# A change to a kernel

A Trainium2 kernel in Tile for eight cores. Each change is traced through the code before it is run; then its result is given, and at the end why.

## The reference

~~~python
import numpy as np
import jax
import jax.numpy as jnp
def _softmax(x, axis=-1):
    return jax.nn.softmax(x, axis=axis)
def _gelu(x):
    return jax.nn.gelu(x, approximate=True)
def _silu(x):
    return jax.nn.silu(x)
def _sigmoid(x):
    return jax.nn.sigmoid(x)
def _layernorm(x, axis=-1, eps=1e-05):
    m = jnp.mean(x, axis=axis, keepdims=True)
    v = jnp.var(x, axis=axis, keepdims=True)
    return (x - m) / jnp.sqrt(v + eps)
def _scatter_add(tgt, idx, src, axis=0):
    return tgt.at[idx].add(src)
def _segment_sum(src, seg, n):
    return jax.ops.segment_sum(src, seg, n)
kernel_name = 'mk_adj_preln_d2_adj_r2_4a18cd'
def setup_float32(seed: int=0):
    np.random.seed(seed)
    _w = jnp.asarray
    def _rec_inputs():
        import jax
        import jax.numpy as jnp
        _gk = jax.random.key(0)
        x = -0.0005207 + 1.001 * jax.random.normal(jax.random.fold_in(_gk, 1), (2048, 256), jnp.float32)
        _w = (1.0 + jnp.arange(2048, dtype=jnp.float32)) ** (-0.5)
        _w = _w / _w.mean()
        _pij = jnp.clip(0.0078125 * _w[:, None] * _w[None, :], 0.0, 1.0)
        _a = jax.random.uniform(jax.random.fold_in(_gk, 2), (2048, 2048)) < _pij
        _af = _a.astype(jnp.float32)
        adj = _af
        return (x, adj)
    x, adj = _rec_inputs()
    def _L0_gnn_setup():
        import jax, jax.numpy as jnp
        import numpy as np
        N = 2048
        INPUT_DIM = 256
        KEY_DIM = 64
        OUT_DIM = 256
        N_HEADS = 8
        IDENTITY_BIAS = 0.01
        MASK_VAL = 1e+16
        def _xavier(key, shape, gain=np.sqrt(2.0)):
            std = gain * np.sqrt(2.0 / (shape[-2] + shape[-1]))
            return jax.random.normal(key, shape, dtype=jnp.float32) * np.float32(std)
        key = jax.random.key(0)
        kx, ka, kk, kq, kv, ko = jax.random.split(key, 6)
        node_matrix = jax.random.normal(kx, (N, INPUT_DIM), dtype=jnp.float32)
        adjacency_matrix = jax.random.bernoulli(ka, 0.01, (N, N)).astype(jnp.float32)
        Wks = _xavier(kk, (N_HEADS, INPUT_DIM, KEY_DIM))
        Wqs = _xavier(kq, (N_HEADS, INPUT_DIM, KEY_DIM))
        Wvs = _xavier(kv, (N_HEADS, INPUT_DIM, KEY_DIM))
        Wo = _xavier(ko, (N_HEADS, KEY_DIM, OUT_DIM))
        return {'node_matrix': node_matrix, 'adjacency_matrix': adjacency_matrix, 'Wks': Wks, 'Wqs': Wqs, 'Wvs': Wvs, 'Wo': Wo}
    _L0_gnn_all = _L0_gnn_setup()
    _L0_gnn_in = {k: v for k, v in _L0_gnn_all.items() if k in ('Wks', 'Wqs', 'Wvs', 'Wo')}
    del _L0_gnn_all
    def _L1_gnn_setup():
        import jax, jax.numpy as jnp
        import numpy as np
        EPS = 1e-08
        key = jax.random.key(0)
        k1, k2, k3, k4 = jax.random.split(key, 4)
        N, IN, OUT = (4096, 256, 256)
        x = jax.random.normal(k1, (N, IN), dtype=jnp.float32)
        adj = jax.random.uniform(k2, (N, N), dtype=jnp.float32)
        W = jax.random.normal(k3, (OUT, IN), dtype=jnp.float32) * (1.0 / np.sqrt(IN))
        b = jax.random.normal(k4, (OUT,), dtype=jnp.float32) * 0.01
        return {'x': x, 'adj': adj, 'W': W, 'b': b}
    _L1_gnn_all = _L1_gnn_setup()
    _L1_gnn_in = {k: v for k, v in _L1_gnn_all.items() if k in ('W', 'b')}
    del _L1_gnn_all
    return {'x': x, 'adj': adj, 'L0_gnn_Wks': _L0_gnn_in['Wks'], 'L0_gnn_Wqs': _L0_gnn_in['Wqs'], 'L0_gnn_Wvs': _L0_gnn_in['Wvs'], 'L0_gnn_Wo': _L0_gnn_in['Wo'], 'L1_gnn_W': _L1_gnn_in['W'], 'L1_gnn_b': _L1_gnn_in['b']}
def reference_float32(x, adj, L0_gnn_Wks, L0_gnn_Wqs, L0_gnn_Wvs, L0_gnn_Wo, L1_gnn_W, L1_gnn_b):
    import jax
    import jax.numpy as jnp
    def _L0_gnn_ref(node_matrix, adjacency_matrix, Wks, Wqs, Wvs, Wo):
        import jax, jax.numpy as jnp
        import numpy as np
        N = 2048
        INPUT_DIM = 256
        KEY_DIM = 64
        OUT_DIM = 256
        N_HEADS = 8
        IDENTITY_BIAS = 0.01
        MASK_VAL = 1e+16
        def _xavier(key, shape, gain=np.sqrt(2.0)):
            std = gain * np.sqrt(2.0 / (shape[-2] + shape[-1]))
            return jax.random.normal(key, shape, dtype=jnp.float32) * np.float32(std)
        n = node_matrix.shape[0]
        kd = Wks.shape[-1]
        eye = jnp.eye(n, dtype=node_matrix.dtype)
        adj = jnp.maximum(adjacency_matrix, eye)
        q = jnp.einsum('nd,hdk->hnk', node_matrix, Wqs)
        k = jnp.einsum('nd,hdk->hnk', node_matrix, Wks)
        v = jnp.einsum('nd,hdk->hnk', node_matrix, Wvs)
        scores = jnp.einsum('hqk,hmk->hqm', q, k) * kd ** (-0.5)
        scores = scores + IDENTITY_BIAS * eye - MASK_VAL * (1.0 - adj)
        att = jax.nn.softmax(scores, axis=-1)
        return jnp.einsum('hqm,hmk,hko->qo', att, v, Wo)
    def _L1_gnn_ref(x, adj, W, b):
        import jax, jax.numpy as jnp
        import numpy as np
        EPS = 1e-08
        deg = adj.sum(axis=1)
        dis = (deg + EPS) ** (-0.5)
        a_norm = dis[:, None] * adj * dis[None, :]
        h = a_norm @ x
        return h @ W.T + b
    h = jnp.maximum(_layernorm(x, axis=-1), 0.0)
    x = x + _L0_gnn_ref(h, adj, L0_gnn_Wks, L0_gnn_Wqs, L0_gnn_Wvs, L0_gnn_Wo)
    h = jnp.maximum(_layernorm(x, axis=-1), 0.0)
    x = x + _L1_gnn_ref(h, adj, L1_gnn_W, L1_gnn_b)
    return x
_drawn_inputs = setup_float32
def setup_float32(seed=0):
    import zlib
    import numpy as np
    out = dict(_drawn_inputs(seed))
    spreads = {}
    factors = {'L1_gnn_b': 8.0}
    for name, (base, spread) in spreads.items():
        noise = np.random.default_rng([zlib.crc32(name.encode()), seed]).standard_normal(out[name].shape)
        drawn = base * np.exp(spread * noise) if base else spread * noise
        out[name] = jnp.asarray(drawn.astype(out[name].dtype))
    for name, factor in factors.items():
        out[name] = (out[name] * factor).astype(out[name].dtype)
    return out
def setup_inputs():
    return {k: jnp.asarray(v).astype(jnp.bfloat16) for k, v in setup_float32(0).items()}
def reference(**inputs):
    out = reference_float32(**{k: v.astype(jnp.float32) for k, v in inputs.items()})
    return jax.tree.map(lambda v: v.astype(jnp.bfloat16), out)
~~~

## The kernel

This version passes the check below.

~~~python
import math
import concourse.bass as bass
from concourse import mybir
BF = mybir.dt.bfloat16
F32 = mybir.dt.float32
ACT = mybir.ActivationFunctionType
ALU = mybir.AluOpType
GROUPS = [list(range(8))]
N, D, H, KD = 2048, 256, 8, 64
ROWS = 256
NP = 4
VW = KD + 1
POOL_MASKS = (6, 9, 12, 15, 18, 21, 24)
VC = 2 * 2 * VW
def input_shard_spec():
    rows = ("core_a", "core_b", "hbm")
    return {"x": (rows, None), "adj": (rows, None)}
def kernel(tc, ins, outs):
    nc = tc.nc
    out = outs[0]
    x_d, adj_d = ins["x"], ins["adj"]
    wk_d, wq_d, wv_d, wo_d = (ins["L0_gnn_" + k] for k in ("Wks", "Wqs", "Wvs", "Wo"))
    w_d, b_d = ins["L1_gnn_W"], ins["L1_gnn_b"]
    pid = nc.vector.partition_id()
    nc.scalar.preload_act_table_set("natural_log_exp_and_others")
    with (
        tc.sbuf_pool(name="const", bufs=1) as cp,
        tc.sbuf_pool(name="work", bufs=3) as wp,
        tc.psum_pool(name="psum", bufs=1) as pp,
    ):
        kr = [cp.tile([128, 8, ROWS], BF, name=f"kr{i}") for i in range(NP)]
        vr = [cp.tile([128, 8, VC], BF, name=f"vr{i}") for i in range(NP)]
        hr = [cp.tile([128, 8, D + 2], BF, name=f"hr{i}") for i in range(2)]
        recs = cp.tile([128, 2, NP, 2], F32, name="recs")
        ones = cp.tile([128, 1], BF, name="ones")
        half = cp.tile([128, 1], F32, name="half")
        orr = [cp.tile([128, 8, D], BF, name=f"orr{i}") for i in range(2)]
        shared = [*kr, *vr, *hr, *orr]
        x_sb = cp.tile([128, 2, D], BF, name="x_sb")
        wl = {nm: cp.tile([128, H, 2 * KD], BF, name="w" + nm) for nm in "kqv"}
        lnd = cp.tile([128, 4], F32, name="lnd")
        wl2 = {nm: cp.tile([128, 2, 2 * KD], BF, name="w2" + nm) for nm in "kq"}
        wr = {nm: [cp.tile([128, 2, n], BF, name=f"r{nm}{n}") for n in (128, 384)] for nm in "kq"}
        adj_sb = [cp.tile([128, N], BF, name=f"adj{t}") for t in range(2)]
        wo_sb = cp.tile([128, NP, D], BF, name="wo_sb")
        w_sb = cp.tile([128, 2, D], BF, name="w_sb")
        b_sb = cp.tile([128, D], BF, name="b_sb")
        ident = cp.tile([128, 128], BF, name="ident")
        eyeb = cp.tile([128, 128], BF, name="eyeb")
        eps = cp.tile([128, 2], F32, name="eps")
        ks = [cp.tile([128, ROWS], BF, name=f"ks{i}") for i in range(NP)]
        vs = cp.tile([128, NP, 2, 2, VW], BF, name="vs")
        qz = [cp.tile([128, 2, 2, 128], BF, name=f"qz{c}") for c in range(NP)]
        hn = cp.tile([128, 2, D], BF, name="hn")
        hT = [cp.tile([128, 2, 128], BF, name=f"hT{t}") for t in range(2)]
        AT = [cp.tile([128, 16, 128], BF, name=f"AT{t}") for t in range(2)]
        raw = cp.tile([128, 2, 128], BF, name="raw")
        delta = cp.tile([128, 2, 128], BF, name="delta")
        minus = cp.tile([128, 1], BF, name="minus")
        deg = cp.tile([128, 2], F32, name="deg")
        dis = cp.tile([128, 2], F32, name="dis")
        wT = cp.tile([128, 2, D], BF, name="wT")
        xb = cp.tile([128, 2, D], F32, name="xb")
        gT = cp.tile([128, 2, 2, 128], BF, name="gT")
        def load_w(nm, src, eng, h0, h1):
            dst = wl2[nm] if h1 == 2 else wl[nm]
            eng.dma_start(out=dst[:, 0:h1 - h0, :], in_=src[h0:h1, :, :].rearrange("h (p i) k -> p h (i k)", i=2))
        def reorder_w(nm, part, eng):
            src, n = ((wl2[nm], 2), (wl[nm], 6))[part]
            eng.tensor_copy(out=wr[nm][part][:].rearrange("p i (h k) -> p h i k", h=n),
                            in_=src[:, 0:n, :].rearrange("p h (i k) -> p h i k", i=2))
        def load_adj(t):
            nc.sync.dma_start(out=adj_sb[t][:], in_=adj_d[t * 128:(t + 1) * 128, :])
        def hold(t):
            nc.gpsimd.memset(t, 0.0)
        def layernorm_stats(src, name):
            st = wp.tile([128, 6], F32, name="st" + name)
            nc.vector.bn_stats(st[:], src)
            mv = wp.tile([128, 2], F32, name="mv" + name)
            nc.vector.bn_aggr(mv[:], st[:])
            return mv
        def rsqrt(dst, src, eps_ap):
            ln = wp.tile(list(src.shape), F32, name="ln")
            nc.scalar.activation(ln[:], src, ACT.Ln, bias=eps_ap)
            nc.scalar.activation(dst, ln[:], ACT.Exp, scale=-0.5)
        def slow_rows(t, gather):
            bias = wp.tile([128, N], F32, name="slow_bias", bufs=1)
            adjm = wp.tile([128, N], BF, name="slow_adj", bufs=1)
            nc.vector.tensor_copy(out=adjm[:], in_=adj_sb[t][:])
            own = bass.ds(pid * ROWS + t * 128, 128)
            nc.vector.tensor_tensor(out=adjm[:, own], in0=adjm[:, own], in1=ident[:], op=ALU.max)
            nc.vector.tensor_scalar(out=bias[:], in0=adjm[:], scalar1=-1.0, scalar2=1e16, op0=ALU.add, op1=ALU.mult)
            eye = wp.tile([128, 128], F32, name="slow_eye", bufs=1)
            nc.vector.tensor_scalar_mul(out=eye[:], in0=ident[:], scalar1=0.01)
            nc.vector.tensor_tensor(out=bias[:, own], in0=bias[:, own], in1=eye[:], op=ALU.add)
            x1 = pp.tile([128, D], F32, name="slow_x1", tag="tr")
            nc.tensor.matmul(x1[:], ident[:], x_sb[:, t, :], start=True, stop=False)
            for c in range(NP):
                att = wp.tile([128, 2, KD], BF, name="slow_att")
                for hh in range(2):
                    S = wp.tile([128, N], F32, name="slow_s", bufs=1)
                    for j in range(4):
                        ps = pp.tile([128, 512], F32, name="slow_sc", tag="sc", bufs=3)
                        nc.tensor.matmul(ps[:], qz[c][:, t, hh, :], kr[c][:, 2 * j:2 * j + 2, :].rearrange("p r q -> p (r q)"), start=True, stop=True)
                        cols = slice(512 * j, 512 * j + 512)
                        nc.vector.scalar_tensor_tensor(out=S[:, cols], in0=ps[:], scalar=KD ** -0.5, in1=bias[:, cols],
                                                       op0=ALU.mult, op1=ALU.add)
                    top = wp.tile([128, 1], F32, name="slow_top")
                    nc.vector.tensor_reduce(out=top[:], in_=S[:], axis=mybir.AxisListType.X, op=ALU.max)
                    neg = wp.tile([128, 1], F32, name="slow_neg")
                    nc.vector.tensor_scalar_mul(out=neg[:], in0=top[:], scalar1=-1.0)
                    p = wp.tile([128, N], BF, name="slow_p", bufs=1)
                    nc.scalar.activation(p[:], S[:], ACT.Exp, bias=neg[:])
                    pT = wp.tile([128, 16, 128], BF, name="slow_pt", bufs=1)
                    for g in range(2):
                        tp = pp.tile([128, 8, 128], BF, name="slow_tp", tag="sc", bufs=3)
                        for k in range(8):
                            nc.tensor.transpose(tp[:, k, :], p[:, (8 * g + k) * 128:(8 * g + k + 1) * 128], ident[:])
                        nc.vector.tensor_copy(out=pT[:, 8 * g:8 * g + 8, :], in_=tp[:])
                    a = pp.tile([128, VW], F32, name="slow_av", tag="av")
                    for kt in range(16):
                        o = ((kt % 2) * 2 + hh) * VW
                        nc.tensor.matmul(a[:], pT[:, kt, :], vr[c][:, kt // 2, o:o + VW], start=kt == 0, stop=kt == 15)
                    rec = wp.tile([128, 1], F32, name="slow_rec")
                    nc.vector.reciprocal(rec[:], a[:, KD:VW])
                    nc.vector.tensor_scalar_mul(out=att[:, hh, :], in0=a[:, 0:KD], scalar1=rec[:])
                tp = pp.tile([128, 128], BF, name="slow_atp", tag="sc", bufs=3)
                nc.tensor.transpose(tp[:], att[:].rearrange("p h k -> p (h k)"), ident[:])
                attT = wp.tile([128, 128], BF, name="slow_attT")
                nc.vector.tensor_copy(out=attT[:], in_=tp[:])
                nc.tensor.matmul(x1[:], attT[:], wo_sb[:, c, :], start=False, stop=c == 3)
            mv = layernorm_stats(x1[:], "s")
            ln = wp.tile([128, 1], F32, name="slow_ln")
            nc.scalar.activation(ln[:], mv[:, 1:2], ACT.Ln, bias=eps[:, 0:1])
            sc = wp.tile([128, 1], F32, name="slow_rs")
            nc.scalar.activation(sc[:], ln[:], ACT.Exp, scale=-0.5, bias=lnd[:, 2 + t:3 + t])
            xm = wp.tile([128, D], F32, name="slow_xm")
            nc.vector.tensor_scalar(out=xm[:], in0=x1[:], scalar1=mv[:, 0:1], scalar2=0.0, op0=ALU.subtract, op1=ALU.max)
            h1 = wp.tile([128, D + 2], BF, name="slow_h1")
            nc.vector.memset(h1[:, D:D + 2], 0.0)
            nc.vector.tensor_scalar_mul(out=h1[:, 0:D], in0=xm[:], scalar1=sc[:])
            gather(hr[t], h1[:])
            nc.vector.tensor_tensor(out=xb[:, t, :], in0=x1[:], in1=b_sb[:], op=ALU.add)
        with (
            tc.collective(replica_groups=GROUPS, shared_outs=[t[:] for t in shared], sems=len(shared)) as cc,
            tc.manual_schedule(),
        ):
            sem = {id(t): s for t, s in zip(shared, cc.sems)}
            def gather(dst, src):
                inc = cc.remote_dma_broadcast_einops(dst[:], src, remote_sem=sem[id(dst)], repeat="R p f -> S p R f")
                cc.wait_inc(sem[id(dst)], inc, acquire=[dst[:]])
            def warm_up(n, src, tag):
                ps = pp.tile([128, 128], F32, name="warm", tag=tag, bufs=3 if tag == "sc" else 1)
                for _ in range(n):
                    nc.tensor.matmul(ps[:], src, src, start=True, stop=True)
            nc.sync.dma_start(out=x_sb[:], in_=x_d[:, :].rearrange("(t p) d -> p t d", p=128))
            load_w("k", wk_d, nc.scalar, 0, 2)
            load_w("q", wq_d, nc.scalar, 0, 2)
            load_adj(0)
            load_w("k", wk_d, nc.sync, 2, 8)
            load_w("v", wv_d, nc.scalar, 0, 8)
            nc.gpsimd.memset(ones[:], 1.0)
            nc.gpsimd.memset(half[:], -0.5)
            nc.gpsimd.memset(minus[:], -1.0)
            nc.vector.memset(eps[:, 0:1], 1e-5)
            nc.vector.memset(eps[:, 1:2], 1e-8)
            nc.gpsimd.memset(ident[:], 0.0)
            nc.gpsimd.affine_select(out=ident[:], in_=ident[:], compare_op=ALU.not_equal, fill=1.0, base=0,
                                    pattern=[[-1, 128]], channel_multiplier=1)
            nc.vector.memset(qz[0][:], 0.0)
            nc.gpsimd.memset(vs[:], 1.0)
            for c in range(1, NP):
                nc.gpsimd.memset(qz[c][:], 0.0)
            nc.gpsimd.tensor_scalar(out=eyeb[:], in0=ident[:], scalar1=math.exp(0.01), scalar2=0.0, op0=ALU.mult, op1=ALU.add)
            mvs = [layernorm_stats(x_sb[:, t, :], f"a{t}") for t in range(2)]
            rss = []
            for t in range(2):
                rs = wp.tile([128, 1], F32, name=f"rs{t}")
                rsqrt(rs[:], mvs[t][:, 1:2], eps[:, 0:1])
                rss.append(rs)
            for t in range(2):
                nc.vector.tensor_scalar(out=hn[:, t, :], in0=x_sb[:, t, :], scalar1=mvs[t][:, 0:1], scalar2=rss[t][:],
                                        op0=ALU.subtract, op1=ALU.mult)
            reorder_w("k", 0, nc.vector)
            warm_up(30, qz[0][:, 0, 0, :], "sc")
            for t in range(2):
                hp = pp.tile([128, 2, 128], BF, name="hp", tag="sc", bufs=3)
                for i in range(2):
                    nc.tensor.transpose(hp[:, i, :], hn[:, t, i::2], ident[:])
                nc.vector.tensor_scalar_max(out=hT[t][:], in0=hp[:], scalar1=0.0)
            def project(nm, c):
                ps = pp.tile([128, ROWS], F32, name="pj" + nm, tag="av" if nm == "k" else "tr")
                for t in range(2):
                    for i in range(2):
                        nc.tensor.matmul(ps[:, t * 128:(t + 1) * 128], wr[nm][c > 0][:, i, max(c - 1, 0) * 128:max(c, 1) * 128],
                                         hT[t][:, i, :], start=i == 0, stop=i == 1)
                return ps
            def project_k(c, eng):
                ps = project("k", c)
                if eng is nc.scalar:
                    eng.copy(ks[c][:], ps[:])
                else:
                    eng.tensor_copy(out=ks[c][:], in_=ps[:])
            def project_q(c):
                ps = project("q", c)
                for hh in range(2):
                    r = slice(hh * 64, hh * 64 + 64)
                    nc.vector.tensor_copy(out=qz[c][r, :, hh, :], in_=ps[r, :].rearrange("p (t q) -> p t q", t=2))
            def transpose_adj(t, k0, n, tag, eng):
                ps = pp.tile([128, n, 128], BF, name="tp", tag=tag, bufs=3 if tag == "sc" else 1)
                for k in range(n):
                    nc.tensor.transpose(ps[:, k, :], adj_sb[t][:, (k0 + k) * 128:(k0 + k + 1) * 128], ident[:])
                dst = AT[t][:, k0:k0 + n, :]
                if eng is nc.scalar:
                    eng.copy(dst, ps[:])
                else:
                    eng.tensor_copy(out=dst, in_=ps[:])
            def diagonal(t):
                return AT[t][:, bass.ds(pid * 2 + t, 1), :]
            def patch_adj(t):
                nc.vector.tensor_copy(out=raw[:, t:t + 1, :], in_=diagonal(t))
                nc.vector.tensor_tensor(out=diagonal(t), in0=raw[:, t:t + 1, :], in1=eyeb[:].unsqueeze(1), op=ALU.max)
            def project_v(t, tag):
                ps = pp.tile([128, H, KD], F32, name="vp", tag=tag, bufs=3)
                for i in range(2):
                    nc.tensor.matmul(ps[:], hT[t][:, i, :], wl["v"][:, :, i * KD:(i + 1) * KD],
                                     start=i == 0, stop=i == 1)
                return ps
            def store_v(ps, t, eng):
                dst, src = vs[:, :, t, :, 0:KD], ps[:].rearrange("p (c h) k -> p c h k", c=NP)
                if eng is nc.scalar:
                    eng.copy(dst, src)
                else:
                    eng.tensor_copy(out=dst, in_=src)
            def send_v(c):
                gather(vr[c], vs[:, c, :, :, :].rearrange("p t h w -> p (t h w)"))
            def send_k(c):
                gather(kr[c], ks[c][:])
            def count_degrees(t):
                nc.vector.tensor_tensor(out=delta[:, t:t + 1, :], in0=diagonal(t), in1=raw[:, t:t + 1, :], op=ALU.subtract)
                ps = pp.tile([128, 1], F32, name="dg", tag="tr")
                for kt in range(16):
                    nc.tensor.matmul(ps[:], AT[t][:, kt, :], ones[:], start=kt == 0, stop=False)
                nc.tensor.matmul(ps[:], delta[:, t, :], minus[:], start=False, stop=True)
                nc.vector.tensor_copy(out=deg[:, t:t + 1], in_=ps[:])
            reorder_w("q", 0, nc.vector)
            project_k(0, nc.scalar)
            send_k(0)
            hold(wl["q"][0:1, 0, 0:1])
            load_w("q", wq_d, nc.sync, 2, 8)
            transpose_adj(0, 0, 8, "sc", nc.scalar)
            reorder_w("k", 1, nc.vector)
            project_q(0)
            transpose_adj(0, 8, 8, "sc", nc.vector)
            project_k(1, nc.scalar)
            project_k(2, nc.scalar)
            store_v(project_v(0, "sc"), 0, nc.scalar)
            vp1 = project_v(1, "sc")
            patch_adj(0)
            store_v(vp1, 1, nc.vector)
            send_k(1)
            send_v(0)
            send_v(1)
            send_k(2)
            steps = [(t, c, g) for t in range(2) for c in range(NP) for g in range(4)]
            P, av, atT, wo = {}, {}, {}, {}
            def pieces(s):
                return [slice(0, 4)] if s < 31 else [slice(0, 2), slice(2, 4)]
            def scores(s):
                t, c, g = steps[s]
                ps = pp.tile([128, 4, 2, 128], F32, name="sc", tag="sc", bufs=3)
                for k in range(4):
                    kt = 4 * g + k
                    nc.tensor.matmul(ps[:, k, :, :], kr[c][:, kt // 2, (kt % 2) * 128:(kt % 2) * 128 + 128], qz[c][:, t, :, :],
                                     start=True, stop=True)
                p = wp.tile([128, 4, 2, 128], BF, name="p", bufs=11)
                for k in pieces(s):
                    nc.scalar.activation(p[:, k], ps[:, k], ACT.Exp, scale=KD ** -0.5)
                P[s] = p
            def mask(s):
                t, c, g = steps[s]
                p = P[s]
                m = AT[t][:, 4 * g:4 * g + 4, :].unsqueeze(2).broadcast_to([128, 4, 2, 128])
                for k in pieces(s):
                    eng = nc.gpsimd if s in POOL_MASKS else nc.vector
                    eng.tensor_tensor(out=p[:, k], in0=p[:, k], in1=m[:, k], op=ALU.mult)
            def values(s):
                t, c, g = steps[s]
                p = P.pop(s)
                if g == 0:
                    av[t, c] = pp.tile([128, 2, VW], F32, name="av", tag="av")
                a = av[t, c]
                for k in range(4):
                    kt = 4 * g + k
                    for hh in range(2):
                        o = ((kt % 2) * 2 + hh) * VW
                        nc.tensor.matmul(a[:, hh, :], p[:, k, hh, :], vr[c][:, kt // 2, o:o + VW],
                                         start=kt == 0 and hh == 0, stop=kt == 15, skip_group_check=True)
            def normalise(t, c):
                a = av.pop((t, c))
                rec = recs[:, t, c, :].unsqueeze(2)
                nc.vector.reciprocal(rec, a[:, :, KD:VW])
                att = wp.tile([128, 2, KD], BF, name="att")
                nc.vector.tensor_tensor(out=att[:], in0=a[:, :, 0:KD], in1=rec.broadcast_to([128, 2, KD]), op=ALU.mult)
                atT[t, c] = att
            def transpose_att(t, c):
                last = t == 1 and c == 3
                tp = pp.tile([128, 128], BF, name="atp", tag="sc" if last else "tr", bufs=3 if last else 1)
                nc.tensor.transpose(tp[:], atT[t, c][:].rearrange("p h k -> p (h k)"), ident[:])
                attT = wp.tile([128, 128], BF, name="attT", bufs=5)
                nc.vector.tensor_copy(out=attT[:], in_=tp[:])
                atT[t, c] = attT
            def project_out(t, cs):
                if t not in wo:
                    wo[t] = pp.tile([128, D], F32, name="wo", tag="tr")
                    if t == 1:
                        nc.tensor.matmul(wo[t][:], ident[:], x_sb[:, t, :], start=True, stop=False)
                for c in cs:
                    nc.tensor.matmul(wo[t][:], atT[t, c][:], wo_sb[:, c, :], start=t == 0 and c == 0, stop=c == 3)
                if t == 0:
                    x1 = wp.tile([128, D], F32, name="x1")
                    nc.vector.tensor_tensor(out=x1[:], in0=wo[t][:], in1=x_sb[:, t, :], op=ALU.add)
                    wo[t] = x1
            row = {}
            def row_stats(t):
                row[t] = layernorm_stats(wo[t][:], "b")
            def row_scale(t):
                mv = row[t]
                sc = wp.tile([128, 1], F32, name="sc1")
                if t == 0:
                    ve = wp.tile([128, 1], F32, name="ve")
                    nc.gpsimd.tensor_tensor(out=ve[:], in0=mv[:, 1:2], in1=eps[:, 0:1], op=ALU.add)
                    nc.gpsimd.tensor_tensor(out=ve[:], in0=ve[:], in1=half[:], op=ALU.pow)
                    nc.gpsimd.tensor_tensor(out=sc[:], in0=ve[:], in1=dis[:, 0:1], op=ALU.mult)
                else:
                    ln = wp.tile([128, 1], F32, name="lnv")
                    nc.scalar.activation(ln[:], mv[:, 1:2], ACT.Ln, bias=eps[:, 0:1])
                    nc.scalar.activation(sc[:], ln[:], ACT.Exp, scale=-0.5, bias=lnd[:, 2 + t:3 + t])
                xm = wp.tile([128, D], F32, name="xm")
                nc.vector.tensor_scalar(out=xm[:], in0=wo[t][:], scalar1=mv[:, 0:1], scalar2=0.0, op0=ALU.subtract, op1=ALU.max)
                h1 = wp.tile([128, D + 2], BF, name="h1")
                nc.vector.memset(h1[:, D + 1:D + 2], 0.0)
                low = wp.tile([128, 8], F32, name="low")
                rec = recs[:, t, :, :].rearrange("p c h -> p (c h)")
                nc.vector.tensor_scalar(out=low[:], in0=rec, scalar1=1e20, scalar2=None, op0=ALU.is_lt)
                good = wp.tile([128, 8], F32, name="good")
                nc.vector.scalar_tensor_tensor(out=good[:], in0=rec, scalar=1e-30, in1=low[:], op0=ALU.is_gt, op1=ALU.mult,
                                               accum_out=h1[:, D:D + 1])
                row[t] = xm, sc, h1
            def row_send(t):
                xm, sc, h1 = row[t]
                nc.vector.tensor_scalar_mul(out=h1[:, 0:D], in0=xm[:], scalar1=sc[:])
                gather(hr[t], h1[:])
                nc.vector.tensor_copy(out=diagonal(t), in_=raw[:, t:t + 1, :])
                (nc.vector if t else nc.gpsimd).tensor_tensor(out=xb[:, t, :], in0=wo[t][:], in1=b_sb[:], op=ALU.add)
            def degree_scales():
                nc.gpsimd.tensor_tensor(out=lnd[:, 0:2], in0=deg[:], in1=eps[:, 1:2].broadcast_to([128, 2]), op=ALU.add)
                nc.gpsimd.tensor_tensor(out=dis[:], in0=lnd[:, 0:2], in1=half[:].broadcast_to([128, 2]), op=ALU.pow)
            def log_scales():
                nc.scalar.activation(lnd[:, 2:4], dis[:], ACT.Ln)
            G = {}
            def spread(kh, it, Rs):
                if it not in G:
                    G[it] = pp.tile([128, 2, 128], F32, name="gps", tag="sc", bufs=3)
                for R in Rs:
                    for d in range(2):
                        nc.tensor.matmul(G[it][:, d, :], hr[kh][:, R, d * 128:(d + 1) * 128], AT[it][:, 2 * R + kh, :],
                                         start=kh == 0 and R == 0 and d == 0, stop=kh == 1 and R == 7,
                                         skip_group_check=True)
            def transpose_w():
                ps = pp.tile([128, 2, D], BF, name="wtp", tag="av")
                for o in range(2):
                    for d in range(2):
                        nc.tensor.transpose(ps[:, d, o * 128:(o + 1) * 128], w_sb[:, o, d * 128:(d + 1) * 128], ident[:])
                nc.vector.tensor_copy(out=wT[:], in_=ps[:])
            extra = {}
            def at(s, *fns):
                extra.setdefault(s, []).extend(fns)
            def load_adj1():
                hold(adj_sb[1][0:1, 0:1])
                load_adj(1)
            def late_loads():
                hold(wo_sb[0:1, 0, 0:1])
                nc.sync.dma_start(out=wo_sb[:], in_=wo_d[:, :, :].rearrange("(c h2) k o -> (h2 k) c o", h2=2))
                hold(w_sb[0:1, 0, 0:1])
                nc.sync.dma_start(out=w_sb[:], in_=w_d[:, :].rearrange("(t p) d -> p t d", p=128))
                hold(b_sb[0:1, 0:1])
                nc.sync.dma_start(out=b_sb[:], in_=b_d[:].unsqueeze(0).broadcast_to([128, D]))
            at(0, lambda: reorder_w("q", 1, nc.vector), load_adj1)
            at(2, lambda: project_q(1))
            at(2, lambda: project_k(3, nc.vector))
            at(2, lambda: send_k(3), lambda: send_v(2), lambda: send_v(3), late_loads)
            at(3, lambda: project_q(2))
            at(4, lambda: project_q(3))
            for j in range(4):
                at(12 + j, lambda j=j: transpose_adj(1, 4 * j, 4, "tr", nc.vector))
            at(16, lambda: patch_adj(1))
            at(5, lambda: count_degrees(0))
            at(17, lambda: count_degrees(1))
            at(18, degree_scales)
            at(33, log_scales)
            def when(s):
                n = s + (7 if s < 4 else 6 if s < 8 else 5 if s < 24 else 4 if s < 28 else 3 if s < 31 else 2)
                return n + 1 if s % 4 == 0 and 0 < s < 28 else n + (s == 28)
            order = {}
            for s in range(32):
                order.setdefault(when(s), []).append(s)
            last = max(order)
            for t in range(2):
                for c in range(NP):
                    e = when(16 * t + 4 * c + 3)
                    at(e, lambda t=t, c=c: normalise(t, c))
                    if t == 1 and c == 3:
                        at(e, lambda: transpose_att(1, 3), lambda: project_out(1, [3]), lambda: row_stats(1), lambda: row_scale(1),
                           lambda: row_send(1))
                        continue
                    at(e + 1, lambda t=t, c=c: transpose_att(t, c))
                    if c == 2 and t == 1:
                        at(e + 2, lambda t=t: project_out(t, [0, 1, 2]))
                    if c == 3:
                        at(e + 2, lambda t=t: project_out(t, [0, 1, 2, 3]))
                        at(e + 3, lambda t=t: row_stats(t), lambda t=t: row_scale(t))
                        at(e + 5, lambda t=t: row_send(t))
            for s in range(last + 1):
                if s < 32:
                    scores(s)
                if 2 <= s < 34:
                    mask(s - 2)
                for v in order.get(s, ()):
                    values(v)
                for f in extra.get(s, ()):
                    f()
            transpose_w()
            for it in range(2):
                spread(0, it, range(8))
            warm_up(14, ident[:], "av")
            def drain(t, sums):
                nc.vector.tensor_copy(out=gT[:, t, :, :], in_=sums)
            def finish(t, w_tag, send):
                ops = pp.tile([128, D], F32, name="ops", tag=w_tag, bufs=1)
                for d in range(2):
                    nc.tensor.matmul(ops[:], gT[:, t, d, :], wT[:, d, :], start=d == 0, stop=d == 1)
                ob = wp.tile([128, D], BF, name="ob")
                nc.vector.scalar_tensor_tensor(out=ob[:], in0=ops[:], scalar=dis[:, t:t + 1], in1=xb[:, t, :],
                                               op0=ALU.mult, op1=ALU.add)
                send(orr[t], ob[:])
            def store(t, eng):
                eng.dma_start(out=out[:, :].rearrange("(r t p) d -> t p r d", t=2, p=128)[t], in_=orr[t][:])
            spread(1, 0, range(8))
            drain(0, G[0][:])
            spread(1, 1, range(5))
            finish(0, "av", gather)
            spread(1, 1, range(5, 8))
            drain(1, G[1][:])
            finish(1, "tr", gather)
            for t in range(2):
                store(t, nc.sync)
            cnt = pp.tile([128, 8], F32, name="cnt", tag="av")
            for t in range(2):
                nc.tensor.matmul(cnt[0:1, :], ones[:], hr[t][:, :, D], start=t == 0, stop=t == 1)
            total = wp.tile([1, 1], F32, name="total")
            nc.vector.tensor_reduce(out=total[:], in_=cnt[0:1, :], axis=mybir.AxisListType.X, op=ALU.add)
            bad = wp.tile([1, 1], mybir.dt.int32, name="bad")
            nc.vector.tensor_scalar(out=bad[:], in0=total[:], scalar1=8.0 * N - 0.5, scalar2=None, op0=ALU.is_lt)
        ET = mybir.EngineType
        flag = nc.values_load(bad[0:1, 0:1], engines=(ET.PE, ET.DVE, ET.Activation, ET.Pool, ET.SP), min_val=0, max_val=1)
        with tc.If(flag != 0, preferred_fallthrough_block=False):
            with tc.collective(replica_groups=GROUPS, shared_outs=[t[:] for t in (*hr, *orr)], sems=4) as cc:
                sem = {id(t): q for t, q in zip((*hr, *orr), cc.sems)}
                def gather(dst, src):
                    inc = cc.remote_dma_broadcast_einops(dst[:], src, remote_sem=sem[id(dst)], repeat="R p f -> S p R f")
                    cc.wait_inc(sem[id(dst)], inc, acquire=[dst[:]])
                for t in range(2):
                    slow_rows(t, gather)
                gs = pp.tile([128, 2, 2, 128], F32, name="gps", tag="sc", bufs=3)
                for it in range(2):
                    for kh in range(2):
                        for R in range(8):
                            for d in range(2):
                                nc.tensor.matmul(gs[:, it, d, :], hr[kh][:, R, d * 128:(d + 1) * 128], AT[it][:, 2 * R + kh, :],
                                                 start=it == 0 and kh == 0 and R == 0 and d == 0, stop=kh == 1 and R == 7,
                                                 skip_group_check=True)
                for t in range(2):
                    drain(t, gs[:, t, :, :])
                    finish(t, "av", gather)
                    store(t, nc.scalar)
~~~

## The check

Each version is built for the chip and then run in the instruction-level simulator with its race detector on. The run must end, and the outputs must be finite and agree with the reference within bounds. A version can fail by a data race, a semaphore race, a deadlock, NaN or inf, wrong values, a read of memory that it has not written, or a refusal by the build. The simulator fills memory that was never written with NaN and refuses most reads of bytes that still belong to an earlier tile. Tile gives a tile its slot at its first write; tiles of one tag take their slots in the order in which the code first writes them, while other ready work may be reordered; a deadlock over slots is found when the kernel is built.

## Change 1, to the kernel above

~~~diff
--- before.py
+++ after.py
@@ -10,7 +10,7 @@
 ROWS = 256
 NP = 4
 VW = KD + 1
-POOL_MASKS = (6, 9, 12, 15, 18, 21, 24)
+POOL_MASKS = (6, 9, 11, 14, 17, 20, 23)
 VC = 2 * 2 * VW
 def input_shard_spec():
     rows = ("core_a", "core_b", "hbm")
@@ -189,7 +189,7 @@
                     nc.tensor.transpose(hp[:, i, :], hn[:, t, i::2], ident[:])
                 nc.vector.tensor_scalar_max(out=hT[t][:], in0=hp[:], scalar1=0.0)
             def project(nm, c):
-                ps = pp.tile([128, ROWS], F32, name="pj" + nm, tag="av" if nm == "k" else "tr")
+                ps = pp.tile([128, ROWS], F32, name="pj" + nm, tag="av" if nm == "k" or c == 2 else "tr")
                 for t in range(2):
                     for i in range(2):
                         nc.tensor.matmul(ps[:, t * 128:(t + 1) * 128], wr[nm][c > 0][:, i, max(c - 1, 0) * 128:max(c, 1) * 128],
@@ -206,20 +206,24 @@
                 for hh in range(2):
                     r = slice(hh * 64, hh * 64 + 64)
                     nc.vector.tensor_copy(out=qz[c][r, :, hh, :], in_=ps[r, :].rearrange("p (t q) -> p t q", t=2))
-            def transpose_adj(t, k0, n, tag, eng):
-                ps = pp.tile([128, n, 128], BF, name="tp", tag=tag, bufs=3 if tag == "sc" else 1)
+            def transpose_adj(t, k0, n, eng, pieces=1):
+                ps = pp.tile([128, n, 128], BF, name="tp", tag="sc", bufs=3)
                 for k in range(n):
                     nc.tensor.transpose(ps[:, k, :], adj_sb[t][:, (k0 + k) * 128:(k0 + k + 1) * 128], ident[:])
-                dst = AT[t][:, k0:k0 + n, :]
-                if eng is nc.scalar:
-                    eng.copy(dst, ps[:])
-                else:
-                    eng.tensor_copy(out=dst, in_=ps[:])
+                m = n // pieces
+                for j in range(pieces):
+                    dst, src = AT[t][:, k0 + j * m:k0 + (j + 1) * m, :], ps[:, j * m:(j + 1) * m, :]
+                    if eng is nc.scalar:
+                        eng.copy(dst, src)
+                    else:
+                        eng.tensor_copy(out=dst, in_=src)
             def diagonal(t):
                 return AT[t][:, bass.ds(pid * 2 + t, 1), :]
             def patch_adj(t):
                 nc.vector.tensor_copy(out=raw[:, t:t + 1, :], in_=diagonal(t))
                 nc.vector.tensor_tensor(out=diagonal(t), in0=raw[:, t:t + 1, :], in1=eyeb[:].unsqueeze(1), op=ALU.max)
+            def patch_delta(t):
+                nc.vector.tensor_tensor(out=delta[:, t:t + 1, :], in0=diagonal(t), in1=raw[:, t:t + 1, :], op=ALU.subtract)
             def project_v(t, tag):
                 ps = pp.tile([128, H, KD], F32, name="vp", tag=tag, bufs=3)
                 for i in range(2):
@@ -237,7 +241,6 @@
             def send_k(c):
                 gather(kr[c], ks[c][:])
             def count_degrees(t):
-                nc.vector.tensor_tensor(out=delta[:, t:t + 1, :], in0=diagonal(t), in1=raw[:, t:t + 1, :], op=ALU.subtract)
                 ps = pp.tile([128, 1], F32, name="dg", tag="tr")
                 for kt in range(16):
                     nc.tensor.matmul(ps[:], AT[t][:, kt, :], ones[:], start=kt == 0, stop=False)
@@ -248,10 +251,10 @@
             send_k(0)
             hold(wl["q"][0:1, 0, 0:1])
             load_w("q", wq_d, nc.sync, 2, 8)
-            transpose_adj(0, 0, 8, "sc", nc.scalar)
+            transpose_adj(0, 0, 8, nc.scalar)
             reorder_w("k", 1, nc.vector)
             project_q(0)
-            transpose_adj(0, 8, 8, "sc", nc.vector)
+            transpose_adj(0, 8, 8, nc.vector)
             project_k(1, nc.scalar)
             project_k(2, nc.scalar)
             store_v(project_v(0, "sc"), 0, nc.scalar)
@@ -387,17 +390,17 @@
                 hold(b_sb[0:1, 0:1])
                 nc.sync.dma_start(out=b_sb[:], in_=b_d[:].unsqueeze(0).broadcast_to([128, D]))
             at(0, lambda: reorder_w("q", 1, nc.vector), load_adj1)
-            at(2, lambda: project_q(1))
-            at(2, lambda: project_k(3, nc.vector))
-            at(2, lambda: send_k(3), lambda: send_v(2), lambda: send_v(3), late_loads)
-            at(3, lambda: project_q(2))
-            at(4, lambda: project_q(3))
-            for j in range(4):
-                at(12 + j, lambda j=j: transpose_adj(1, 4 * j, 4, "tr", nc.vector))
-            at(16, lambda: patch_adj(1))
-            at(5, lambda: count_degrees(0))
-            at(17, lambda: count_degrees(1))
-            at(18, degree_scales)
+            at(1, lambda: project_k(3, nc.vector))
+            at(2, lambda: project_q(1), lambda: send_k(3), lambda: send_v(2), lambda: send_v(3), late_loads)
+            at(4, lambda: project_q(2))
+            at(5, lambda: patch_delta(0))
+            at(6, lambda: project_q(3))
+            at(9, lambda: count_degrees(0))
+            at(12, lambda: transpose_adj(1, 0, 16, nc.vector, 4))
+            at(15, lambda: patch_adj(1))
+            at(16, lambda: patch_delta(1))
+            at(18, lambda: count_degrees(1))
+            at(19, degree_scales)
             at(33, log_scales)
             def when(s):
                 n = s + (7 if s < 4 else 6 if s < 8 else 5 if s < 24 else 4 if s < 28 else 3 if s < 31 else 2)
@@ -414,13 +417,13 @@
                         at(e, lambda: transpose_att(1, 3), lambda: project_out(1, [3]), lambda: row_stats(1), lambda: row_scale(1),
                            lambda: row_send(1))
                         continue
-                    at(e + 1, lambda t=t, c=c: transpose_att(t, c))
+                    at(e + 2, lambda t=t, c=c: transpose_att(t, c))
                     if c == 2 and t == 1:
-                        at(e + 2, lambda t=t: project_out(t, [0, 1, 2]))
+                        at(e + 3, lambda t=t: project_out(t, [0, 1, 2]))
                     if c == 3:
-                        at(e + 2, lambda t=t: project_out(t, [0, 1, 2, 3]))
-                        at(e + 3, lambda t=t: row_stats(t), lambda t=t: row_scale(t))
-                        at(e + 5, lambda t=t: row_send(t))
+                        at(e + 3, lambda t=t: project_out(t, [0, 1, 2, 3]))
+                        at(e + 4, lambda t=t: row_stats(t), lambda t=t: row_scale(t))
+                        at(e + 6, lambda t=t: row_send(t))
             for s in range(last + 1):
                 if s < 32:
                     scores(s)
~~~

### Trace

1. The hunks, in order.
 - `POOL_MASKS`: the Pool takes mask steps 11, 14, 17, 20, 23 instead of 12, 15, 18, 21, 24.
 - `project`: the q projection for c == 2 moves from tag "tr" to tag "av".
 - `transpose_adj`: the tag is always "sc"; the evacuation can be cut into `pieces`. Touches `AT[t]`.
 - `patch_delta`: new; writes `delta[:, t]` from the diagonal of `AT[t]` and `raw`.
 - `count_degrees`: loses that subtract.
 - Two pre-loop calls of `transpose_adj`: new argument list only.
 - The `at(...)` table: k(3) at 1; q(1) and the sends at 2; q(2) at 4; delta(0) at 5; q(3) at 6; degrees(0) at 9; one 16-block transpose of adj 1 at 12; patch, delta and degrees for t=1 at 15, 16, 18; scales at 19.
 - Tail of each head pair: `transpose_att` at e+2, `project_out` at e+3, stats at e+4, send at e+6; each was one trip earlier.

2. Pool masks. Does the GpSimd operand set stay legal? `mask` reads `p` and `AT[t]` and writes `p`, all in SBUF; PSUM, which the Trainium skill's PSUM page forbids to GpSimd, is not touched. Step 17 belongs to t=1 and is masked at trip 19, after `AT[1]` is filled (12) and patched (15). Closed.

3. Time table for `values`, computed from `when`. For s=0..3 it gives 7, 8, 9, 10. For s=4..7: 11, 11, 12, 13. For s=8..11: 14, 14, 15, 16. For 12..15: 18, 18, 19, 20. For 16..19: 22, 22, 23, 24. For 20..23: 26, 26, 27, 28. For 24..27: 29, 29, 30, 31. For 28..31: 32, 32, 33, 33. So e = `when(16 * t + 4 * c + 3)` is 10, 13, 16, 20 for t=0 and 24, 28, 31, 33 for t=1. `last = max(order)` is 33.

4. Tag "av", one slot. Could q(2) there collide with an accumulator? k(3) is written at trip 1 and copied out at once by `tensor_copy`; q(2) is written at 4 and drained by its two copies. The first `av[0, 0]` is written at trip 7. Later accumulators start at 11, 14, 18, 22, 26, 29, 32, each after `normalise` at 10, 13, 16, 20, 24, 28, 31. One tenant follows another in code order, so no slot cycle forms.

5. Tag "tr", one slot. Tenants in order: q(0) before the loop, q(1) at 2, q(3) at 6, degrees(0) at 9, the attention transposes of t=0 at 12, 15, 18, 22, degrees(1) at 18, `wo[0]` at 23, the transposes of t=1 at 26, 30, 33. At 18 degrees(1) was registered earlier, so it runs first and copies `deg` out before `transpose_att(0, 2)`. `wo[0]` is copied to `x1` inside `project_out`. Each tenant is read out before the next writes. No deadlock here.

6. Tag "sc". The new tile is [128, 16, 128] bf16, that is 16 * 128 * 2 = 4096 bytes per partition, equal to the scores tile 4 * 2 * 128 * 4 = 4096. Three slots take six banks, "av" and "tr" one each: eight banks, as before. Each transpose writes 256 bytes at a multiple of 256, so none crosses a 2 KiB bank. With `pieces` = 4, m = 4 and the four copies cover blocks 0-3, 4-7, 8-11, 12-15: all of `AT[1]`. They read the tile directly after the PE writes it, so the slot returns.

7. Is `AT[1]` ready for its readers? The load is issued at trip 0 through `load_adj1`; the transpose is at 12, the patch at 15, delta(1) at 16, the degree matmuls at 18, and the first mask of t=1 (s=16) at trip 18. Code order writes before each read. Does the single transpose lose the separate "tr" turns as protection? Those were only slot turns, not waits that any reader of `AT[1]` needs.

8. `delta`. For t=0 it is written at 5 from the patched diagonal and `raw` from `patch_adj(0)` before the loop, and read at 9. The diagonal is restored in `row_send(0)`, now at 26, after the last t=0 mask at trip 17. For t=1 it is written at 16 and read at 18. `degree_scales` at 19 precedes `row_scale(0)` at 24 and `log_scales` at 33. Order holds.

9. Query and key readiness. `scores` for c=1 begin at trip 4, c=2 at 8, c=3 at 12; q(1), q(2), q(3) are at 2, 4, 6, and k(3) at 1 with its send at 2. `reorder_w("q", 1, ...)` is at 0. All written before read.

10. The shifted tail. For t=0: transposes at 12, 15, 18, 22, `project_out(0, ...)` at 23, stats 24, send 26. For t=1, c=0 and c=1: transposes at 26 and 30. For t=1, c=2, e = 31: `at(e + 2, ...)` puts the transpose at 33, and `at(e + 3, lambda t=t: project_out(t, [0, 1, 2]))` puts the projection at 34. Is there a trip 34? The loop is `for s in range(last + 1):`, with last = 33, so trips are 0 to 33. `extra[34]` is looked up by nothing else. In the passing version this entry stood at 33.

11. What does trip 33 then do? In registration order: `log_scales`, `transpose_att(1, 2)`, `normalise(1, 3)`, `transpose_att(1, 3)`, `project_out(1, [3])`, then stats, scale and send. Does `project_out(1, [3])` fail on a missing key? No: `if t not in wo:` holds, so it creates `wo[1]` and issues `nc.tensor.matmul(wo[t][:], ident[:], x_sb[:, t, :], start=True, stop=False)`. Then `for c in cs` runs only c=3, with start False and stop True. The group is well formed, as the PSUM page of the Trainium skill describes a first matmul that clears and a later one that adds; the memory is written and finite.

12. Consequence. `wo[1]` is x plus the output of heads 6 and 7. The terms of c=0, 1, 2, heads 0 to 5, are never added, for 128 of each core's 256 rows. Their `attT` tiles are simply unread, and with five buffers they block nothing.

13. Can anything mend it? The fallback runs only on `bad`, computed from `recs` through the count in h1. All eight `normalise` calls still run, so every `recs` entry is sound and `bad` stays 0. `row_stats(1)` takes the short sum into the layer norm, and `xb[:, 1]` adds it to the output. With Wv and Wo deviations near 0.11 and 512 summed channels, the missing part is of order one, comparable with x itself, far above bf16 rounding.

14. Weighing. Slots, banks, the order of writes and operand legality all close. The dropped entry at 34 is certain on every schedule, raises no race and no unwritten read, and leaves finite numbers. The forecast is wrong values in the t=1 rows, spread further through the gathered `hr[1]` into all rows.

Verdict before the run: it gives wrong values (chance of passing: 3 in 100).

### Result

The version gave wrong values.

~~~text
AssertionError: relative error 5.352296e-01 > 2e-2
assert 0.5352295804055712 < 0.02
~~~

## Trying a fix

Steps 10 to 12 found it: `project_out(1, [0, 1, 2])` is registered at 34, past the last trip 33, so the relative error 5.352296e-01 against 2e-2 comes from heads 0 to 5 missing in `wo[1]`. The repair must run that call in trip 33, after `transpose_att(1, 2)` and before `project_out(1, [3])`.

~~~diff
--- before.py
+++ after.py
@@ -420,5 +420,5 @@
                     at(e + 2, lambda t=t, c=c: transpose_att(t, c))
                     if c == 2 and t == 1:
-                        at(e + 3, lambda t=t: project_out(t, [0, 1, 2]))
+                        at(e + 2, lambda t=t: project_out(t, [0, 1, 2]))
                     if c == 3:
                         at(e + 3, lambda t=t: project_out(t, [0, 1, 2, 3]))
~~~

At e + 2 = 33 the call is registered just after `transpose_att(1, 2)` and before the c=3 work, so `wo[1]` is opened by x and takes c = 0, 1, 2 and then 3. On tag "tr" the transpose is copied to `attT` before `wo[1]` takes the slot, and `transpose_att(1, 3)` uses "sc", so no cycle arises. Three earlier `attT` tiles and the last fit in five buffers. What remains is a second value fault hidden behind the first. Chance of passing: 95 in 100.

The patched version passed the check.

The run confirms that the t=1 rows come back within bounds once the projection stands in trip 33; the patched version was not run on a chip. The patch cures the fault and adds only the waits that the restored matmuls need for their own operands. It gives up only the one-trip delay of this one `project_out`; its transpose stays at `e + 2`. By the code, the list at `at(e, lambda: transpose_att(1, 3), ...)` could also carry the call; no run tested that.

## Why change 1 failed

A call filed with `at` is issued only if its key is a trip that `for s in range(last + 1):` visits, since `extra.get(s, ())` is asked for no other. The rule comes from the code. Before the change the transpose stood at `e + 1` and the projection at `e + 2`, and with e = 31 the later of them fell on the last trip, with none to spare.

The instructions are never issued, so a chip would leave out the same terms.

The trace in hindsight. The forecast was right. Step 10 decided it by testing trip 34 against the loop bound, and step 11 showed why no missing key stops the build. The `when` table in step 3 recounts correctly.

Step 13 has one false number: "512 summed channels, the missing part". The dropped part is c=0, 1, 2, six heads of 64, so 384 channels; 512 is the full sum. Three smaller slips change nothing in the verdict. Step 1's "each was one trip earlier" does not hold for the last pair, t=1 and c=3, whose entries stay at e. Step 5's list of "tr" tenants leaves out `wo[1]`. Step 14's "into all rows" is too wide, since `hr[1]` reaches only a row whose adjacency row has an entry in a t=1 column.

The first result settles that the fallback did not mend the rows. The patched version keeps every other line of the change and passes, so the check found no second fault behind the first.

To carry over. When scheduled calls in a table keyed by trip are moved later, recompute each key for its last loop values and compare it with the last trip the loop visits; here an entry past the end vanished without an error.
